# A change to a kernel

A Trainium2 kernel in raw Bass. Each change is traced through the code before it is run; then its result is given, and at the end why.

## The inputs

From the reference program:

~~~python
kernel_name = 'mk_gps_d1_gnn_r8_1ba78e'
~~~

The reference program's inputs, by name, type and shape:

~~~text
x: float32 [1250, 1024]
src: int32 [20000]
dst: int32 [20000]
L0_gnn_W_self0: float32 [1024, 1024]
L0_gnn_W_neigh0: float32 [1024, 1024]
L0_gnn_b0: float32 [1024]
L0_gnn_W_self1: float32 [1024, 1024]
L0_gnn_W_neigh1: float32 [1024, 1024]
L0_gnn_b1: float32 [1024]
L0_mix_Wq: float32 [1024, 1024]
L0_mix_bq: float32 [1024]
L0_mix_Wk: float32 [1024, 1024]
L0_mix_bk: float32 [1024]
L0_mix_Wv: float32 [1024, 1024]
L0_mix_bv: float32 [1024]
L0_mix_Wo: float32 [1024, 1024]
L0_mix_bo: float32 [1024]
L0_ffn_w_gate: float32 [384, 1024]
L0_ffn_w_up: float32 [384, 1024]
L0_ffn_w_down: float32 [1024, 384]
~~~

## The kernel

This version passes the check below. Parts that the changes do not touch are left out, as marked.

~~~python
from contextlib import ExitStack
import concourse.bass as bass
from concourse import mybir
F32 = mybir.dt.float32
F16 = mybir.dt.float16
I32 = mybir.dt.int32
ALU = mybir.AluOpType
ACT = mybir.ActivationFunctionType
AX = mybir.AxisListType
ABSMAX = bass.bass_isa.ReduceOp.max
P = 128
MAGIC = 1.5 * 2.0 ** 23
XSCALE = 1024.0
S_H, MAX_S, S_FW, Q_X, Q_U, Q_G, Q_GS, Q_O, S_DN, TMP, TMP2, DFAC, INV_O, INV_S = (
    0, 1, 2, 4, 6, 8, 10, 12, 14, 16, 18, 20, 21, 22)
WO_, WN0, WN1, WS1 = range(4)
X2, MG, MGS, MU, MO = range(5)
class Steps:
    def __init__(self, eng, sem):
        self.eng, self.sem, self.k = eng, sem, 0
    def __call__(self, ins):
        self.k += 1
        ins.then_inc(self.sem, 1)
        self.eng.wait_ge(self.sem, self.k)
def build(nc, x, src, dst, Ws0, Wn0, b0, Ws1, Wn1, b1, Wq, bq, Wk, bk, Wv, bv, Wo, bo, wgate, wup, wdown, out):
    N, D = x.shape
    E = src.shape[0]
    I = wup.shape[0]
    KC = D // P
    NT = 10
    TP = N // NT
    NP = N + 6
    ET, EP = 160, E // 160
    EH = ET // 2
    NPC = 8
    CPP = ET // NPC
    CELLS = P * 12240
    NZ = 6
    IC = I // P
    BLK = 32
    NBLK = D // BLK
    NF = 3 * IC
    HD = D // 2
    NR = 4
    NCOLS = [(a, min(a + 512, N)) for a in range(0, N, 512)]
    FCOLS = [(a, a + 2 * TP) for a in range(0, N, 2 * TP)]
    NR_F = len(FCOLS)
    UG = [(m, r) for m in (1, 0) for r in range(NR_F)]
    OCOLS = [(0, TP), (TP, 4 * TP), (4 * TP, N)]
    assert E % ET == 0 and D % P == 0 and I % P == 0 and N % NT == 0 and EP == TP and (N + 3) * N <= CELLS
    ctx = ExitStack()
    with ctx:
        top = [16512]
        def region(nbytes):
            at = top[0]
            top[0] += -(-nbytes // 32) * 32
            assert top[0] <= 229312, top[0]
            return at
        def size(shape, dt):
            n = 4 if dt in (F32, I32) else 2
            for s in shape[1:]:
                n *= s
            return n
        def sb(name, shape, dt, offset=None):
            if offset is None:
                offset = region(size(shape, dt))
            return nc.alloc_sbuf_tensor_at(name, shape, dt, offset=offset)
        class Area:
            def __init__(self, at, end):
                self.at, self.end = at, end
            def __call__(self, name, shape, dt):
                t = nc.alloc_sbuf_tensor_at(name, shape, dt, offset=self.at)
                self.at += -(-size(shape, dt) // 64) * 64
                assert self.at <= self.end, (name, self.at - self.end)
                return t
        RA = region(40192)
        RB = region(40960)
        RC = region(40960)
        RD = region(NT * NP * 2)
        RF = region(NR * 4096)
        RE = region(2 * 16384)
        RG = region(10240)
        RZ = top[0]
        xnT = sb("xnT", [P, KC, 2, NP], F16, RA)
        hT = sb("hT", [P, KC, 2, NP], F16, RA)
        x2nT = sb("x2nT", [P, KC, N], F32, RA)
# ... lines 87 to 89 left out
        VT = sb("VT", [P, KC, 2, NP], F16, RB)
        P16 = sb("P16", [P, NT, 2, D], F16, RB)
        codeT = sb("codeT", [P, KC, 2, N], F16, RB)
        whl = sb("whl", [P, 4, 2, KC, P], F16, RC)
        T = sb("T", [P, 2, N], F32, RC + 16384)
# ... lines 95 to 97 left out
        AT = sb("AT", [P, NT, NP], F16, RD)
        raw = sb("raw", [P, NR, D], F32, RF)
        xs2 = sb("xs2", [P, 2, D], F32, RF)
        U = sb("U", [P, IC * N], F32, RD)
        G = sb("G", [P, IC * N], F32, RD + 15008)
# ... lines 103 to 131 left out
        bias = const("bias", [P, 4, KC], F32)
# ... lines 133 to 149 left out
        sv = const("sv", [P, 24], F32)
        kv = const("kv", [P, 4], F32)
        omax = const("omax", [P, 3, NR_F * IC], F32)
        neg_magic = const("neg_magic", [P, 1], F32)
        pos_magic = const("pos_magic", [P, 1], F32)
# ... lines 155 to 162 left out
        s_ug = const("s_ug", [P, NF], F32)
# ... lines 164 to 169 left out
        ps = ctx.enter_context(nc.psum_tensor("ps", [P, 4096], F32))
        ps16 = ps[:, :].bitcast(F16)
        def bank(b, n=1):
            return ps[:, b * 512:(b + n) * 512]
        def acc(par):
            return ps[:, par * 1536:par * 1536 + 1536]
        s_scr = nc.dram_tensor("s_scratch", (D, N), F32, kind="Internal").ap()
        diag_scr = nc.dram_tensor("diag_scratch", (P * (P + 1),), F32, kind="Internal").ap()
        key_scr = nc.dram_tensor("key_scratch", (E,), F32, kind="Internal").ap()
        at_scr = [nc.dram_tensor(f"at_scratch{b}", (CELLS, 1), F32, kind="Internal").ap() for b in range(2)]
        w_scr = nc.dram_tensor("w_scratch", (NF, P, 2 * D), F16, kind="Internal").ap()
        def sem(name):
            return ctx.enter_context(nc.semaphore(name))
# ... lines 183 to 219 left out
        fw_max, fw_all, fw_s, fw_hi, fwt_done, fwt_free = (
            sem(n) for n in ("fw_max", "fw_all", "fw_s", "fw_hi", "fwt_done", "fwt_free"))
        ag1_done, ag1_half, ag1_free = sem("ag1_done"), sem("ag1_half"), sem("ag1_free")
        v2_ok, std2_ok, ln2_ok, xs2_ok, xt2_done, xt2_free = (
            sem(n) for n in ("v2_ok", "std2_ok", "ln2_ok", "xs2_ok", "xt2_done", "xt2_free"))
        qx_ok, s_ug_ok, c_lin, c_hi, c_lo = (sem(n) for n in ("qx_ok", "s_ug_ok", "c_lin", "c_hi", "c_lo"))
        ug_done, ug_free = sem("ug_done"), [sem("ug_free0"), sem("ug_free1")]
        g_step, g_round, gs_step, gs_round, u_step, u_round, o_step, o_round = (
            sem(n) for n in ("g_step", "g_round", "gs_step", "gs_round", "u_step", "u_round", "o_step", "o_round"))
        gate_ok, sig_ok, o_code, o_hi, o_lo = (sem(n) for n in ("gate_ok", "sig_ok", "o_code", "o_hi", "o_lo"))
        dn_done, dn_free = sem("dn_done"), sem("dn_free")
        def acc_of(c):
            return acc(c % 2)
        def turned_to(t):
            return bank(6 if t % 2 == 0 else 4, 2)
        NORMED = ((0, 2), (2, 5), (5, 8), (8, NT))
        TOGETHER = [(0, 0, 2), (0, 2, 6)] + [(g, 0, 4) for g in range(1, KC)]
        def sums_of(n):
            g, a, b = TOGETHER[n]
            at_n = bank(3) if n == 0 else bank(7)[:, 8 * (n % 2):8 * (n % 2) + 8]
            return at_n[:, a:b]
        def w_sums_of(w):
            return bank(7)[:, 32 + KC * w:32 + KC * (w + 1)]
        XW = (Wq, Wk, Wv, Ws0)
        MW = {WN0: Wn0, WO_: Wo, WN1: Wn1, WS1: Ws1}
        BQ, BK, BV, B0 = range(4)
        ring, at = [], {}
        def enter(*entry):
            at[entry] = len(ring)
            ring.append(entry)
# ... lines 250 to 261 left out
        def behind(n, t, *entry):
            enter(*entry)
            jobs.setdefault((n, t), []).append(entry)
# ... lines 265 to 287 left out
        def landed(eng, r):
            eng.wait_ge(raw_in[r % NR], 16 * (r // NR + 1))
        def worked(eng, r):
            eng.wait_ge(raw_free[r % NR], r // NR + 1)
        def ffn_chunk(j):
            if j < IC:
                return wdown.rearrange("(t p) i -> p t i", p=P)[:, :, j * P:(j + 1) * P]
            m, b = divmod(j - IC, IC)
            return (wup, wgate)[m][b * P:(b + 1) * P, :].rearrange("p (k n) -> p k n", n=P)
        DEG_TILE = 33
        W_SUMS = {9: WN0, 29: WN1, 40: WS1}
        HALVES = ((WO_, 0), (WO_, 1), (WN0, 0), (WN0, 1), (WN1, 0), (WN1, 1), (WS1, 0), (WS1, 1))
        def half_bank(i):
            return bank((i + 5) % 6)
        def ag1_banks(t, h, n=1):
            return bank(2 * ((t + 1) % 3) + h, n)
        PART_TILE = {13 + 2 * s: s for s in range(NT)}
        def part_of(s):
            return (1, s) if s < 6 else (0, s - 6)
        def half_index(w, part):
            return HALVES.index((w, part))
        def w9(j, *of):
            return w_last[:, of[0], of[1]] if j == NF - 1 else w8[:, j, of[0], of[1]]
        SPLIT = TP // 16 * 16
        def load_rows(sp, tile, of, t, done):
            if t + 1 < NT:
                sp.dma_start(tile[:, t, :], of[t * TP:t * TP + P, :]).then_inc(done, 32)
            else:
                sp.dma_start(tile[:SPLIT, t, :], of[t * TP:t * TP + SPLIT, :]).then_inc(done, 16)
                sp.dma_start(tile[SPLIT:TP, t, :], of[t * TP + SPLIT:(t + 1) * TP, :]).then_inc(done, 16)
        def chunks(buf):
            return buf[:, :].rearrange("p (c n) -> p c n", c=IC)
        def cols(c):
            return slice(c * N, (c + 1) * N)
        def rows(t):
            return slice(t * TP, (t + 1) * TP)
        block = ctx.enter_context(nc.Block())
        @block.sync
        def _(sp):
# ... lines 327 to 356 left out
            with nc.allow_non_contiguous_dma(reason="biases, a feature on each partition"):
                for n, b in enumerate((bq, bk, bv, b0)):
                    sp.dma_start(bias[:, n, :], b.rearrange("(k p) -> p k", p=P)).then_inc(bias_in, 16)
            ahead = [NR]
            def load_ahead(n):
                for _ in range(n):
                    if ahead[0] < len(ring):
                        load(ahead[0])
                        ahead[0] += 1
            def load_keys(p):
                if p >= 2:
                    sp.wait_ge(key_used, p - 1)
                sp.dma_start(key_b[:, p % 2, :],
                             key_scr[p * CPP * EP:(p + 1) * CPP * EP].partition_broadcast(P)).then_inc(key_in[p % 2], 16)
# ... lines 371 to 376 left out
            def store_s(g):
                sp.wait_ge(xn_free[1], 2 * g + 2)
                sp.dma_start(s_scr[g * P:(g + 1) * P, :], (S_a, S_b)[g % 2][:, :]).then_inc(s_out[g % 2], 16)
# ... lines 380 to 395 left out
            def after_tile(n, t):
                load_ahead(len(jobs.get((n, t), ())))
            def reload_s(g):
                if g == 0:
                    sp.wait_ge(mm_free, 20)
                elif g == 1:
                    sp.wait_ge(mm_done, 40)
                else:
                    sp.wait_ge(t_ok, g - 1)
                sp.dma_start((S_b, S_c)[g % 2][:, :], s_scr[g * P:(g + 1) * P, :]).then_inc(s_in[g % 2], 16)
# ... lines 406 to 449 left out
        def _(pool):
            steps = Steps(pool, pool_step)
            pool.memset(ones32[:, :], 1.0).then_inc(pads_set, 1)
            pool.memset(neg_magic[:, :], -MAGIC)
            pool.memset(pos_magic[:, :], MAGIC)
            pool.memset(ones16[:, :], 1.0)
            pool.memset(xnT[:, :, :, N:NP], 0.0)
            pool.memset(amax2[:, :, :], 0.0)
            steps(pool.memset(ident16[:, :], 0.0))
            pool.affine_select(out=ident16[:, :], in_=ident16[:, :], compare_op=ALU.not_equal, fill=1.0,
                               base=0, pattern=[[-1, P]], channel_multiplier=1)
            steps(pool.memset(once[:, :], 1.0))
            pool.affine_select(out=once[:, :], in_=once[:, :], compare_op=ALU.is_ge, fill=256.0,
                               base=0, pattern=[[1, EP]], channel_multiplier=-1)
            pool.iota(spare_c[:, :], pattern=[[1, 1]], base=N * N, channel_multiplier=1,
                      allow_small_or_imprecise_dtypes=True).then_inc(pads_set, 1)
            pool.memset(zeros[:, :], 0.0).then_inc(zeros_set, 1)
            def whole(e):
                pool.wait_ge(all_max, e + 1)
                pool.partition_all_reduce(ag[:, e:e + 1], am[:, e:e + 1], P, ABSMAX).then_inc(all_done, 1)
            def ffn_max(j):
                pool.wait_ge(fw_max, j + 1)
                pool.partition_all_reduce(ag_fw[:, j:j + 1], am_fw[:, j:j + 1], P, ABSMAX).then_inc(fw_all, 1)
            pool.wait_ge(zeros_set, 1)
            pool.wait_ge(x_in[NT - 1], 32)
            landed(pool, at["chunk", 0, 3])
            for b in range(2):
                for h in range(NZ):
                    pool.dma_start(at_scr[b].rearrange("(h p c) o -> h p (c o)", h=NZ, p=P)[h],
                                   zeros[:, :]).then_inc(zero_out[b], 16)
            for c in range(ET):
                if c % CPP == 0:
                    pool.wait_ge(cell_ok, c // CPP + 1)
                if c < 2:
                    pool.wait_ge(zero_out[c], 16 * NZ)
                else:
                    pool.wait_ge(scattered[c % 2], 16 * (c // 2))
                pool.indirect_dma_start(
                    out=at_scr[c % 2][:, :], out_offset=bass.IndirectOffsetOnAxis(ap=cell[:, c:c + 1], axis=0),
                    in_=copies[:, c:c + 1], in_offset=None, bounds_check=CELLS - 1, oob_is_err=True,
                    compute_op=ALU.add).then_inc(scattered[c % 2], 16)
            pool.wait_ge(b1_in, 16)
            for t in range(NT):
                pool.wait_ge(mm_free, NT + t + 1)
                pool.tensor_tensor(x_acc[:TP, t, :], x_acc[:TP, t, :], b1_b[:TP, :], ALU.add).then_inc(b1_ok, 1)
            for j in range(NF):
                ffn_max(j)
            for e in (X2, MG, MGS, MU, MO):
                whole(e)
        @block.scalar
        def _(act):
            steps = Steps(act, act_step)
            act.wait_ge(diag_set, 1)
            act.dma_start(diag_scr.rearrange("(p c) -> p c", p=P), diagonal[:, :]).then_inc(diag_out, 16)
            act.wait_ge(diag_out, 16)
            act.dma_start(ident32[:, :], diag_scr[0:P * P].rearrange("(p c) -> p c", p=P)).then_inc(ident_in, 16)
            def deviations(n):
                a, b = NORMED[n]
                act.wait_ge(var_ok, b)
                act.activation(ln[:TP, 1, a:b], ln[:TP, 0, a:b], ACT.Sqrt).then_inc(std_ok, 1)
            def xn_tile(t):
                act.wait_ge(ln_ok, 1 + [a <= t < b for a, b in NORMED].index(True))
                if t >= 2:
                    act.wait_ge(xt_done, t - 1)
                act.activation(xs[:TP, t % 2, :], x_all[:TP, t, :], ACT.Identity, bias=ln[:TP, 3, t:t + 1],
                               scale=ln[:TP, 0, t:t + 1]).then_inc(xs_ok, 1)
            def turned_hi(t):
                act.wait_ge(xt_done, t + 1)
                if t == 0:
                    act.wait_ge(pads_set, 2)
                act.activation(xnT[:, :, 0, rows(t)], turned_to(t).rearrange("p (k n) -> p k n", n=P)[:, :, 0:TP],
                               ACT.Copy).then_inc(xt_hi, 1)
# ... lines 522 to 538 left out
            def chunk_hi(g, i):
                c = 4 * g + i
                act.wait_ge(scale_ok, g + 2 if g > 0 else 1 + i // 2)
                if g > 0:
                    act.wait_ge(xn_done, c - 3)
                act.activation(whl[:, i, 0, :, :].rearrange("p k n -> p (k n)"), raw[:, at["chunk", g, i] % NR, :], ACT.Copy,
                               scale=sc[:, g % 2, i:i + 1]).then_inc(w_hi, 1)
            def half_hi(w, part, j):
                r = at["half", w, part, j]
# ... lines 548 to 563 left out
            def ffn_hi(j):
                r = at["ffn", j]
                act.wait_ge(fw_s, j + 1)
                if j > 0:
                    act.wait_ge(fwt_done, j)
                act.activation(fw16[:, 0, :, :].rearrange("p k n -> p (k n)"), raw[:, r % NR, :], ACT.Copy,
                               scale=sv[:, S_FW:S_FW + 1]).then_inc(fw_hi, 1)
            def job(entry):
                kind, *of = entry
# ... lines 573 to 583 left out
            def v_high(g):
                act.wait_ge(v_ready, g + 1)
                act.activation(VT[:, g, 0, 0:N], Qs[:, :], ACT.Copy).then_inc(v_hi, 1)
            def s_out_tile(g):
                act.wait_ge(xn_done, 4 * g + 4)
                if g >= 2:
                    act.wait_ge(s_out[g % 2], 16 * (g // 2))
                act.activation((S_a, S_b)[g % 2][:, :], acc_of(4 * g + 3)[:, 0:N], ACT.Identity,
                               bias=bias[:, B0, g:g + 1],
                               scale=inv[:, g % 2, 3:4]).then_inc(xn_free[1], 1)
            deviations(0)
            xn_tile(0)
# ... lines 596 to 625 left out
            for g in range(KC):
# ... lines 627 to 630 left out
                act.activation(Qs[:, :], acc_of(4 * g)[:, 0:N], ACT.Identity,
                               bias=bias[:, BQ, g:g + 1], scale=inv[:, par, 0:1]).then_inc(xn_free[0], 1)
                if g + 1 < KC:
                    norms(g + 2, range(4) if g > 0 else (2, 3))
# ... lines 635 to 640 left out
                act.activation(T[:, 0, :], acc_of(4 * g + 1)[:, 0:N], ACT.Identity,
                               bias=bias[:, BK, g:g + 1], scale=inv[:, par, 1:2]).then_inc(xn_free[1], 1)
                act.wait_ge(k_min, g + 1)
                act.activation(T[:, 1, :], T[:, 1, :], ACT.Exp).then_inc(k_exp, 1)
# ... lines 645 to 657 left out
            def behind_tile(i):
                for entry in jobs.get(divmod(i, NT), ()):
                    job(entry)
            for i in range(20):
# ... lines 662 to 664 left out
                behind_tile(i)
            def p_high(i, scale):
                h, t = divmod(i % 20, NT)
                act.wait_ge(mm_done, i + 1)
                act.activation(P16[:TP, t, 0, h * HD:(h + 1) * HD], half_bank(i)[:TP, :], ACT.Copy,
                               scale=scale).then_inc(p_hi, 1)
            for i in range(20, 40):
                p_high(i, 2.0 ** -15)
# ... lines 673 to 682 left out
            def second_norm(t):
                act.wait_ge(ln2_ok, t + 1)
                if t >= 2:
                    act.wait_ge(xt2_done, t - 1)
                act.activation(xs2[:TP, t % 2, :], x_acc[:TP, t, :], ACT.Identity, bias=ln[:TP, 3, t:t + 1],
                               scale=ln[:TP, 2, t:t + 1]).then_inc(xs2_ok, 1)
            def turned_x2(t):
                act.wait_ge(xt2_done, t + 1)
                act.activation(x2nT[:, :, rows(t)],
                               bank(6, 2).rearrange("p (k n) -> p k n", n=P)[:, :, 0:TP],
                               ACT.Copy).then_inc(xt2_free, 1)
            def code_high(r):
                a, b = FCOLS[r]
                act.wait_ge(c_lin, r + 1)
                act.activation(codeT[:, :, 0, a:b], x2nT[:, :, a:b], ACT.Identity,
                               bias=neg_magic[:, :]).then_inc(c_hi, 1)
            for t in range(NT):
                act.wait_ge(v2_ok, t + 1)
                act.activation(ln[:TP, 1, t:t + 1], ln[:TP, 0, t:t + 1], ACT.Sqrt).then_inc(std2_ok, 1)
                second_norm(t)
                if t + 1 < NT:
                    turned_x2(t)
            code_high(0)
            turned_x2(NT - 1)
            for r in range(1, NR_F):
                code_high(r)
            def ug_out(n):
                m, r = UG[n]
                lo, hi = FCOLS[r]
                act.wait_ge(ug_done, n + 1)
                for b in range(IC):
                    last = act.activation((U, G)[m][:, b * N + lo:b * N + hi],
                                          acc(n % 2)[:, b * 512:b * 512 + hi - lo],
                                          ACT.Copy, scale=s_ug[:, IC + IC * m + b:IC + IC * m + b + 1])
                last.then_inc(ug_free[n % 2], 1)
            act.wait_ge(s_ug_ok, 1)
            for n in range(NR_F):
                ug_out(n)
            def round_code(buf, s, sem_out):
                act.activation(buf, buf, ACT.Identity, bias=pos_magic[:, :], scale=sv[:, s + 1:s + 2]).then_inc(sem_out, 1)
            act.wait_ge(g_step, 1)
            for c in range(1, IC):
                round_code(G[:, cols(c)], Q_G, g_round)
            for c in range(IC):
                act.wait_ge(gate_ok, c + 1)
                steps(act.activation(Sg[:, cols(c)], G[:, cols(c)], ACT.Sigmoid))
                act.activation(Sg[:, cols(c)], Sg[:, cols(c)], ACT.Identity, bias=pos_magic[:, :],
                               scale=65536.0).then_inc(sig_ok, 1)
                ug_out(NR_F + c)
            act.wait_ge(gs_step, 1)
            for c in range(1, IC):
                round_code(G[:, cols(c)], Q_GS, gs_round)
            ug_out(2 * NR_F - 2)
            ug_out(2 * NR_F - 1)
            act.wait_ge(u_step, 1)
            for c in range(1, IC):
                round_code(U[:, cols(c)], Q_U, u_round)
            act.wait_ge(o_step, 1)
            for r, (a, b) in enumerate(OCOLS):
                if r == 0:
                    act.wait_ge(o_code, 1)
                else:
                    act.activation(chunks(G)[:, :, a:b], chunks(G)[:, :, a:b], ACT.Identity, bias=pos_magic[:, :],
                                   scale=sv[:, Q_O + 1:Q_O + 2]).then_inc(o_round, 1)
                    act.wait_ge(o_round, r)
                act.activation(o16[:, :, 0, a:b], chunks(G)[:, :, a:b], ACT.Identity,
                               bias=neg_magic[:, :]).then_inc(o_hi, 1)
        @block.tensor
        def _(pe):
            pe.wait_ge(ident_in, 16)
            def turn_xn(t):
                pe.wait_ge(xs_ok, t + 1)
                if t >= 2:
                    pe.wait_ge(xt_free, t - 1)
                for k in range(KC):
                    mm = pe.transpose(turned_to(t)[:, k * P:k * P + TP], xs[:TP, t % 2, k * P:(k + 1) * P],
                                      ident32[:TP, :TP])
                mm.then_inc(xt_done, 1)
            def sums(n):
                g, a, b = TOGETHER[n]
                pe.wait_ge(squares_ok, n + 1)
                if n == 0:
                    pe.wait_ge(pads_set, 1)
                elif n >= 3:
                    pe.wait_ge(scale_ok, n - 1)
                pe.matmul(sums_of(n), ones32[:, :], nq[:, g % 2, a:b], start=True, stop=True).then_inc(sums_ok, 1)
            def w_sums(w):
                worked(pe, at["norm", w, KC - 1])
                pe.matmul(w_sums_of(w), ones32[:, :], mw[:, w, :], start=True, stop=True).then_inc(w_sums_ok, 1)
            def columns(c, n, k0=0, k1=KC):
                i = c % 4
                a, b = NCOLS[n]
                for k in range(k0, k1):
                    for wp, ap in ((0, 0), (0, 1), (1, 0)):
                        mm = pe.matmul(acc_of(c)[:, a:b], whl[:, i, wp, k, :], xnT[:, k, ap, a:b],
                                       start=(k == 0 and wp == 0 and ap == 0), stop=(k == KC - 1 and wp == 1))
                return mm
            def product(c):
                i = c % 4
                worked(pe, at["chunk", c // 4, i])
                if c >= 2:
                    pe.wait_ge(xn_free[c % 2], c // 2)
                for k in range(KC):
                    for wp, ap in ((0, 0), (0, 1), (1, 0)):
                        for a, b in NCOLS:
                            mm = pe.matmul(acc_of(c)[:, a:b], whl[:, i, wp, k, :], xnT[:, k, ap, a:b],
                                           start=(k == 0 and wp == 0 and ap == 0), stop=(k == KC - 1 and wp == 1))
                mm.then_inc(xn_done, 1)
            def degrees(a, b):
                for s in range(NT):
                    for c in range(a, b, 512):
                        d = min(c + 512, b)
                        mm = pe.matmul(bank(6, 2)[:, c - a:d - a], ones16[:TP, :], AT[:TP, s, c:d],
                                       start=(s == 0), stop=(s == NT - 1))
                mm.then_inc(deg_done, 1)
# ... lines 798 to 834 left out
            def turn_ffn(j):
                r = at["ffn", j]
                worked(pe, r)
                if j == 0:
                    pe.wait_ge(so_ok, WS1 + 1)
                else:
                    pe.wait_ge(fwt_free, j)
                for part in range(2):
                    for k in range(KC):
                        o = 6 * 1024 + part * D + k * P
                        mm = pe.transpose(ps16[:, o:o + P], fw16[:, part, k, :], ident16[:, :])
                mm.then_inc(fwt_done, 1)
# ... lines 847 to 903 left out
            def turn_x2(t):
                pe.wait_ge(xs2_ok, t + 1)
                if t == 0:
                    pe.wait_ge(fwt_free, NF)
                else:
                    pe.wait_ge(xt2_free, t)
                for k in range(KC):
                    mm = pe.transpose(bank(6, 2)[:, k * P:k * P + TP], xs2[:TP, t % 2, k * P:(k + 1) * P],
                                      ident32[:TP, :TP])
                mm.then_inc(xt2_done, 1)
            for t in range(NT):
# ... lines 915 to 918 left out
                for h in range(2):
                    for s in range(NT):
                        for part in range(2):
                            mm = pe.matmul(ag1_banks(t, h), AT[:TP, s, t * TP:t * TP + P],
                                           P16[:TP, s, part, h * HD:(h + 1) * HD],
                                           start=(s == 0 and part == 0), stop=(s == NT - 1 and part == 1))
                    if h == 0 and t == NT - 1:
                        mm.then_inc(ag1_half, 1)
                mm.then_inc(ag1_done, 1)
                if t > 0:
                    turn_x2(t - 1)
            pe.wait_ge(ag1_free, NT + 1)
            for n, (m, r) in enumerate(UG):
                if n == 1:
                    turn_x2(NT - 1)
                lo, hi = FCOLS[r]
                pe.wait_ge(c_lo, r + 1)
                if n >= 2:
                    pe.wait_ge(ug_free[n % 2], n // 2)
                for b in range(IC):
                    if r == 0:
                        pe.wait_ge(w9_in[IC + IC * m + b], 16)
                    for k in range(KC):
                        for wp, ap in ((0, 0), (0, 1), (1, 0)):
                            mm = pe.matmul(acc(n % 2)[:, b * 512:b * 512 + hi - lo],
                                           w9(IC + IC * m + b, wp, slice(k * P, (k + 1) * P)),
                                           codeT[:, k, ap, lo:hi], start=(k == 0 and wp == 0 and ap == 0),
                                           stop=(k == KC - 1 and wp == 1))
                mm.then_inc(ug_done, 1)
            pe.wait_ge(ug_free[0], NR_F)
            pe.wait_ge(ug_free[1], NR_F)
            for j in range(IC):
                pe.wait_ge(w9_in[j], 16)
# ... lines 952 to 967 left out
        def _(dve):
# ... lines 969 to 971 left out
            def x_stats(t):
                dve.wait_ge(x_in[t], 32)
                for h in range(2):
                    last = dve.bn_stats(stats2[:TP, h, :], x_all[:TP, t, h * HD:(h + 1) * HD])
                steps(last)
                steps(dve.bn_aggr(mv[:TP, t, :], stats2[:TP, :, :].rearrange("p a b -> p (a b)")))
                dve.tensor_scalar(ln[:TP, 0, t:t + 1], mv[:TP, t, 1:2], 1e-5, None, ALU.add).then_inc(var_ok, 1)
            def x_scale(n):
                a, b = NORMED[n]
                dve.wait_ge(std_ok, n + 1)
                steps(dve.reciprocal(ln[:TP, 2, a:b], ln[:TP, 1, a:b]))
                steps(dve.tensor_scalar(ln[:TP, 0, a:b], ln[:TP, 2, a:b], XSCALE, None, ALU.mult))
                dve.scalar_tensor_tensor(ln[:TP, 3, a:b], mv[:TP, a:b, 0], -1.0, ln[:TP, 0, a:b], ALU.mult,
                                         ALU.mult).then_inc(ln_ok, 1)
            def pow2(to, of, tmp, top=8192.0):
                steps(dve.tensor_scalar(tmp, of, 1e-30, None, ALU.max))
                steps(dve.tensor_scalar(tmp.bitcast(I32), tmp.bitcast(I32), 0x7F800000, 0x7F800000,
                                        ALU.bitwise_and, ALU.bitwise_xor))
                steps(dve.tensor_scalar(to, tmp, top, None, ALU.mult))
            def pow2_norm(to, of, tmp):
                steps(dve.tensor_scalar(tmp, of, 1e-30, None, ALU.max))
                steps(dve.tensor_scalar(tmp.bitcast(I32), tmp.bitcast(I32), 1, 0x007FFFFF,
                                        ALU.logical_shift_right, ALU.bitwise_or))
                steps(dve.tensor_scalar(tmp.bitcast(I32), tmp.bitcast(I32), 0x7FFFFFFF, None, ALU.bitwise_xor))
                steps(dve.tensor_scalar(to, tmp, 2.0 ** -50, None, ALU.mult))
# ... lines 997 to 1010 left out
            def chunk_lo(g, i):
                c = 4 * g + i
                dve.wait_ge(w_hi, c + 1)
                dve.scalar_tensor_tensor(whl[:, i, 1, :, :].rearrange("p k n -> p (k n)"), raw[:, at["chunk", g, i] % NR, :],
                                         sc[:, g % 2, i:i + 1], whl[:, i, 0, :, :].rearrange("p k n -> p (k n)"),
                                         ALU.mult, ALU.subtract).then_inc(raw_free[at["chunk", g, i] % NR], 1)
            def turned_lo(t):
                dve.wait_ge(xt_hi, t + 1)
                dve.tensor_tensor(xnT[:, :, 1, rows(t)], turned_to(t).rearrange("p (k n) -> p k n", n=P)[:, :, 0:TP],
                                  xnT[:, :, 0, rows(t)], ALU.subtract).then_inc(xt_free, 1)
            def cells(p):
                if p == 0:
# ... lines 1023 to 1036 left out
            def counts(s):
                q, k = part_of(s)
                if s == 6:
                    dve.wait_ge(at_ok, 6)
                dve.wait_ge(parts_in[q], 32 * (k + 1))
                dve.tensor_tensor(AT[:, s, 0:N], parts[q][:, 0, 0:N], parts[q][:, 1, 0:N], ALU.add).then_inc(at_ok, 1)
                if s == NT - 1:
                    dve.memset(AT[:, :, N:NP], 0.0).then_inc(at_ok, 1)
# ... lines 1045 to 1078 left out
            def degrees(a, b, n):
                dve.wait_ge(deg_done, n)
                dve.tensor_scalar(dinvb[:, a:b], bank(6, 2)[:, 0:b - a], 1.0, None, ALU.max).then_inc(deg_free, 1)
            def q_part(g):
                dve.wait_ge(xn_free[0], 2 * g + 1)
                dve.tensor_scalar(T[:, 1, :], Qs[:, :], 0.0, None, ALU.min).then_inc(q_min, 1)
                dve.wait_ge(q_exp, g + 1)
                steps(dve.tensor_scalar(T[:, 1, :], T[:, 1, :], 1.0, 1.0, ALU.subtract, ALU.add))
                steps(dve.scalar_tensor_tensor(Qs[:, :], Qs[:, :], 0.0, T[:, 1, :], ALU.max, ALU.add))
            def k_part(g):
                dve.wait_ge(xn_free[1], 2 * g + 1)
                dve.tensor_scalar(T[:, 1, :], T[:, 0, :], 0.0, None, ALU.min).then_inc(k_min, 1)
                dve.wait_ge(k_exp, g + 1)
                steps(dve.tensor_scalar(T[:, 1, :], T[:, 1, :], 1.0, 1.0, ALU.subtract, ALU.add))
                steps(dve.scalar_tensor_tensor(T[:, 0, :], T[:, 0, :], 0.0, T[:, 1, :], ALU.max, ALU.add,
                                               accum_out=kv[:, 0:1]))
                steps(dve.tensor_scalar(T[:, 1, :], Qs[:, :], kv[:, 0:1], 1e-6, ALU.mult, ALU.add))
                dve.reciprocal(T[:, 1, 0:640], T[:, 1, 0:640])
            def v_part(g):
                dve.wait_ge(xn_done, 4 * g + 3)
                dve.scalar_tensor_tensor(T[:, 0, :], acc_of(4 * g + 2)[:, 0:N], inv[:, g % 2, 2:3], T[:, 0, :], ALU.mult,
                                         ALU.mult, accum_out=kv[:, 1:2]).then_inc(xn_free[0], 1)
                dve.reciprocal(T[:, 1, 640:N], T[:, 1, 640:N])
                dve.wait_ge(xn_free[0], 2 * g + 2)
                steps(dve.scalar_tensor_tensor(kv[:, 2:3], kv[:, 0:1], bias[:, BV, g:g + 1], kv[:, 1:2],
                                               ALU.mult, ALU.add))
                steps(dve.tensor_scalar(kv[:, 3:4], kv[:, 2:3], sV[:, g:g + 1], None, ALU.mult))
                dve.scalar_tensor_tensor(Qs[:, :], Qs[:, :], kv[:, 3:4], T[:, 1, :], ALU.mult,
                                         ALU.mult).then_inc(v_ready, 1)
            def v_low(g):
                dve.wait_ge(v_hi, g + 1)
                dve.tensor_tensor(VT[:, g, 1, 0:N], Qs[:, :], VT[:, g, 0, 0:N], ALU.subtract).then_inc(v_lo, 1)
            def weight_scale(w):
                dve.wait_ge(w_sums_ok, w + 1)
# ... lines 1113 to 1142 left out
            def ffn_split(j):
# ... lines 1144 to 1148 left out
                steps(dve.tensor_reduce(am1[:, :], bm[:, :], AX.X, ALU.max))
                dve.tensor_tensor(am_fw[:, j:j + 1], am_fw[:, j:j + 1], am1[:, :], ALU.max).then_inc(fw_max, 1)
                steps(dve.tensor_scalar(bs[:, :], bm[:, :], 1 / 7.0, 1e-12, ALU.mult, ALU.max))
                steps(dve.reciprocal(bi[:, :], bs[:, :]))
# ... lines 1153 to 1160 left out
                dve.scalar_tensor_tensor(fw16[:, 1, :, :].rearrange("p k n -> p (k n)"), flat,
                                         sv[:, S_FW:S_FW + 1], fw16[:, 0, :, :].rearrange("p k n -> p (k n)"),
                                         ALU.mult, ALU.subtract).then_inc(raw_free[r % NR], 1)
            def ffn_turned(j):
                dve.wait_ge(fwt_done, j + 1)
                if j > 0:
                    dve.wait_ge(wst_out, 16 * j)
                dve.tensor_copy(wst[:, :, :].rearrange("p s d -> p (s d)"),
                                ps16[:, 6 * 1024:8 * 1024]).then_inc(fwt_free, 1)
            scaled = set()
            def job(entry):
                kind, *of = entry
                if kind == "half":
                    if of[0] not in scaled:
                        scaled.add(of[0])
                        weight_scale(of[0])
                    half_lo(*of)
                elif kind == "ffn":
                    ffn_split(*of)
# ... lines 1180 to 1205 left out
            def turned(i):
                if i - 1 in turn_at:
                    ffn_turned(turn_at[i - 1])
            def behind_tile(i):
                for entry in jobs.get(divmod(i, NT), ()):
                    job(entry)
            def mix_in(i):
                dve.wait_ge(mm_done, i + 1)
                dve.wait_ge(bo_in, 16)
                b = half_bank(i)[:TP, :]
                h = i // NT
                dve.scalar_tensor_tensor(b, b, sv[:TP, INV_O:INV_O + 1], bo_b[:TP, h * HD:(h + 1) * HD], ALU.mult,
                                         ALU.add).then_inc(m1_ok, 1)
            def mix_out(i):
                h, t = divmod(i, NT)
                to = x_acc[:TP, t, h * HD:(h + 1) * HD]
                dve.wait_ge(gelu_ok, i + 1)
                dve.wait_ge(xacc_in[t], 32)
                dve.tensor_tensor(to, half_bank(i)[:TP, :], to, ALU.add).then_inc(mm_free, 1)
# ... lines 1225 to 1231 left out
            mix_out(19)
            def p_low(i, scale):
                h, t = divmod(i % 20, NT)
                at_p = slice(h * HD, (h + 1) * HD)
                dve.wait_ge(p_hi, i - 19)
                dve.scalar_tensor_tensor(P16[:TP, t, 1, at_p], half_bank(i)[:TP, :], scale, P16[:TP, t, 0, at_p],
                                         ALU.mult, ALU.subtract).then_inc(mm_free, 1)
            for i in range(20, 40):
                p_low(i, 2.0 ** -15)
# ... lines 1241 to 1263 left out
            def h_low(g):
                dve.wait_ge(hh_ok, g + 1)
                dve.scalar_tensor_tensor(hT[:, g, 1, 0:N], Tg[:, g % 2, :], 0.0, hT[:, g, 0, 0:N], ALU.max,
                                         ALU.subtract).then_inc(hl_ok, 1)
            for g in range(KC):
                dve.wait_ge(ag_done, g + 1)
                if g == 0:
                    dve.memset(hT[:, :, :, N:NP], 0.0)
                par = (g + 1) % 2
                dve.tensor_tensor(Tg[:, g % 2, :], acc(par)[:, 0:N], dinvb[:, :], ALU.mult).then_inc(ag_free[par], 1)
                dve.wait_ge(ag_free[par], g // 2 + 1)
                dve.wait_ge(s_in[g % 2], 16 * (g // 2 + 1))
# ... lines 1276 to 1279 left out
                if g >= KC - IC:
                    r = at["down", g - (KC - IC)]
                    landed(dve, r)
                    dve.tensor_reduce(am3[:, g - (KC - IC):g - (KC - IC) + 1], raw[:, r % NR, :], AX.X, ALU.max,
                                      apply_absolute_value=True).then_inc(raw_free[r % NR], 1)
                if g + 1 < KC:
                    h_low(g)
# ... lines 1287 to 1311 left out
                def add_mean(h, n):
                    part = x_acc[:TP, t, h * HD:(h + n) * HD]
                    return dve.scalar_tensor_tensor(part, ag1_banks(t, h, n)[:TP, :], dcol[:TP, t:t + 1], part,
                                                    ALU.mult, ALU.add)
# ... lines 1316 to 1348 left out
            steps(dve.tensor_tensor(amax2[:TP, :, 0:NT], amax2[:TP, :, 0:NT],
                                    ln[:TP, 3, :].unsqueeze(1).to_broadcast([TP, 2, NT]), ALU.add))
            def whole_max(e, of, axes=AX.X):
                dve.tensor_reduce(am[:, e:e + 1], of, axes, ALU.max, apply_absolute_value=True).then_inc(all_max, 1)
                dve.wait_ge(all_done, e + 1)
            def code_step(e, of, s, times, sem_out, axes=AX.X):
                whole_max(e, of, axes)
                steps(dve.tensor_scalar(sv[:, s:s + 1], ag[:, e:e + 1], 1 / 32767.0, 1e-12 * times, ALU.mult, ALU.max))
                dve.reciprocal(sv[:, s + 1:s + 2], sv[:, s:s + 1]).then_inc(sem_out, 1)
                dve.wait_ge(sem_out, 1)
            def code(buf, s, rounded=False):
                if not rounded:
                    steps(dve.tensor_scalar(buf, buf, sv[:, s + 1:s + 2], MAGIC, ALU.mult, ALU.add))
            code_step(X2, amax2[:, :, 0:NT], Q_X, 1.0, qx_ok, AX.XY)
            def code_lin(r):
                a, b = FCOLS[r]
                dve.wait_ge(xt2_free, 2 * (r + 1))
                dve.tensor_scalar(x2nT[:, :, a:b], x2nT[:, :, a:b], sv[:, Q_X + 1:Q_X + 2], MAGIC, ALU.mult,
                                  ALU.add).then_inc(c_lin, 1)
            def code_low(r):
                a, b = FCOLS[r]
                dve.wait_ge(c_hi, r + 1)
                dve.scalar_tensor_tensor(codeT[:, :, 1, a:b], x2nT[:, :, a:b], MAGIC, codeT[:, :, 0, a:b],
                                         ALU.subtract, ALU.subtract).then_inc(c_lo, 1)
            code_lin(0)
            dve.tensor_scalar(s_ug[:, :], i_fw[:, :], sv[:, Q_X:Q_X + 1], None, ALU.mult).then_inc(s_ug_ok, 1)
            for r in range(NR_F):
                if r + 1 < NR_F:
                    code_lin(r + 1)
                code_low(r)
            def max_of(buf, c):
                return dve.tensor_reduce(omax[:, 2, c:c + 1], buf[:, cols(c)], AX.X, ALU.max,
                                         apply_absolute_value=True)
            def ug_max(n):
                m, r = UG[n]
                lo, hi = FCOLS[r]
                dve.wait_ge(ug_free[n % 2], n // 2 + 1)
                return dve.tensor_reduce(omax[:, m, IC * r:IC * (r + 1)], chunks((U, G)[m])[:, :, lo:hi], AX.X,
                                         ALU.max, apply_absolute_value=True)
            for n in range(NR_F):
                last = ug_max(n)
            steps(last)
            code_step(MG, omax[:, 1, :], Q_G, 1.0, g_step)
# ... lines 1392 to 1399 left out
            for c in range(IC):
                dve.wait_ge(sig_ok, c + 1)
                steps(dve.tensor_scalar(Sg[:, cols(c)], Sg[:, cols(c)], MAGIC + 65535.0, MAGIC, ALU.min, ALU.max))
                steps(dve.scalar_tensor_tensor(G[:, cols(c)], Sg[:, cols(c)], MAGIC, G[:, cols(c)], ALU.subtract,
                                               ALU.mult))
                last = max_of(G, c)
                ug_max(NR_F + c)
            steps(last)
            code_step(MGS, omax[:, 2, 0:IC], Q_GS, 65536.0, gs_step)
            for c in range(IC):
                if c > 0:
                    dve.wait_ge(gs_round, c)
                code(G[:, cols(c)], Q_GS, rounded=c > 0)
                steps(dve.tensor_scalar(G[:, cols(c)], G[:, cols(c)], MAGIC, None, ALU.subtract))
            ug_max(2 * NR_F - 2)
            steps(ug_max(2 * NR_F - 1))
            code_step(MU, omax[:, 0, :], Q_U, 1.0, u_step)
            steps(dve.tensor_scalar(sv[:, TMP:TMP + 1], sv[:, Q_GS:Q_GS + 1], sv[:, Q_U:Q_U + 1], 1 / 65536.0,
                                    ALU.mult, ALU.mult))
            steps(dve.tensor_scalar(sv[:, TMP2:TMP2 + 1], sv[:, TMP:TMP + 1], 1 / 32767.0, None, ALU.mult))
            for c in range(IC):
                if c > 0:
                    dve.wait_ge(u_round, c)
                code(U[:, cols(c)], Q_U, rounded=c > 0)
                steps(dve.scalar_tensor_tensor(G[:, cols(c)], U[:, cols(c)], MAGIC, G[:, cols(c)], ALU.subtract,
                                               ALU.mult))
                last = max_of(G, c)
            steps(last)
            whole_max(MO, omax[:, 2, 0:IC])
            steps(dve.tensor_scalar(sv[:, Q_O:Q_O + 1], ag[:, MO:MO + 1], sv[:, TMP2:TMP2 + 1], 1e-12,
                                    ALU.mult, ALU.max))
            steps(dve.reciprocal(sv[:, TMP2:TMP2 + 1], sv[:, Q_O:Q_O + 1]))
            dve.tensor_scalar(sv[:, Q_O + 1:Q_O + 2], sv[:, TMP2:TMP2 + 1], sv[:, TMP:TMP + 1], None,
                              ALU.mult).then_inc(o_step, 1)
            dve.wait_ge(o_step, 1)
            def o_low(r):
                a, b = OCOLS[r]
                dve.wait_ge(o_hi, r + 1)
                dve.scalar_tensor_tensor(o16[:, :, 1, a:b], chunks(G)[:, :, a:b], MAGIC, o16[:, :, 0, a:b],
                                         ALU.subtract, ALU.subtract).then_inc(o_lo, 1)
            a, b = OCOLS[0]
            dve.tensor_scalar(chunks(G)[:, :, a:b], chunks(G)[:, :, a:b], sv[:, Q_O + 1:Q_O + 2], MAGIC, ALU.mult,
# ... lines 1442 to 1451 left out
_INS = ["x", "src", "dst", "L0_gnn_W_self0", "L0_gnn_W_neigh0", "L0_gnn_b0", "L0_gnn_W_self1",
        "L0_gnn_W_neigh1", "L0_gnn_b1", "L0_mix_Wq", "L0_mix_bq", "L0_mix_Wk", "L0_mix_bk", "L0_mix_Wv",
        "L0_mix_bv", "L0_mix_Wo", "L0_mix_bo", "L0_ffn_w_gate", "L0_ffn_w_up", "L0_ffn_w_down"]
_OUTS = [((1250, 1024), "float32")]
def kernel(**inputs):
# ... lines 1457 to 1462 left out
    for name in _INS:
        a = _np.ascontiguousarray(inputs[name])
        arrays[f"in_{name}_dram"] = a
        args.append(nc.dram_tensor(f"in_{name}_dram", a.shape, _mybir.dt.from_np(a.dtype), kind="ExternalInput").ap())
    for i, (shape, dtype) in enumerate(_OUTS):
        dt = _mybir.dt.from_np(_np.dtype(dtype))
        args.append(nc.dram_tensor(f"out_{i}_dram", shape, dt, kind="ExternalOutput").ap())
# ... lines 1470 to 1474 left out
~~~

## The check

Each version is built for the chip and then run in the instruction-level simulator with its race detector on. The run must end, and the outputs must be finite and agree with the reference within bounds. A version can fail by a data race, a semaphore race, a deadlock, NaN or inf, wrong values, a read of memory that it has not written, or a refusal by the build. The simulator fills memory that was never written with NaN and refuses most reads of bytes that still belong to an earlier tile. The race detector takes semaphore waits and drains, with what follows from them, as order. Queue order serves between TensorE's matmuls and transposes, except in the row-tile case below; on another engine it does not order a compute instruction's write after an earlier compute instruction's read, whatever the distance. It also counts as data races, when nothing orders them, two engines on one PSUM bank and 32-partition quadrant, reads included; two matmuls from different row tiles of one tiling mode into one bank and quadrant; and two Pool instructions in which different Q7 cores both read or both write the same 16 partitions, the cores being counted from each operand's start partition. A wait on an engine's compute instruction covers its earlier compute instructions. Most reads of SBUF or PSUM bytes last written under another tensor's name are refused, padding included.

## Change 1, to the kernel above

~~~diff
--- before.py
+++ after.py
@@ -46,6 +46,7 @@
     FCOLS = [(a, a + 2 * TP) for a in range(0, N, 2 * TP)]
     NR_F = len(FCOLS)
     UG = [(m, r) for m in (1, 0) for r in range(NR_F)]
+    PIECES = [(0, 0, KC // 2), (0, KC // 2, KC)] + [(r, 0, KC) for r in range(1, NR_F)]
     OCOLS = [(0, TP), (TP, 4 * TP), (4 * TP, N)]
     assert E % ET == 0 and D % P == 0 and I % P == 0 and N % NT == 0 and EP == TP and (N + 3) * N <= CELLS
     ctx = ExitStack()
@@ -226,6 +227,7 @@
         ug_done, ug_free = sem("ug_done"), [sem("ug_free0"), sem("ug_free1")]
         g_step, g_round, gs_step, gs_round, u_step, u_round, o_step, o_round = (
             sem(n) for n in ("g_step", "g_round", "gs_step", "gs_round", "u_step", "u_round", "o_step", "o_round"))
+        u_last = sem("u_last")
         gate_ok, sig_ok, o_code, o_hi, o_lo = (sem(n) for n in ("gate_ok", "sig_ok", "o_code", "o_hi", "o_lo"))
         dn_done, dn_free = sem("dn_done"), sem("dn_free")
         def acc_of(c):
@@ -494,8 +496,13 @@
                 pool.tensor_tensor(x_acc[:TP, t, :], x_acc[:TP, t, :], b1_b[:TP, :], ALU.add).then_inc(b1_ok, 1)
             for j in range(NF):
                 ffn_max(j)
-            for e in (X2, MG, MGS, MU, MO):
+            for e in (X2, MG, MGS, MU):
                 whole(e)
+            c = IC - 1
+            pool.wait_ge(u_round, 1)
+            pool.scalar_tensor_tensor(G[:, cols(c)], U[:, cols(c)], MAGIC, G[:, cols(c)], ALU.subtract,
+                                      ALU.mult).then_inc(u_last, 1)
+            whole(MO)
         @block.scalar
         def _(act):
             steps = Steps(act, act_step)
@@ -691,10 +698,11 @@
                 act.activation(x2nT[:, :, rows(t)],
                                bank(6, 2).rearrange("p (k n) -> p k n", n=P)[:, :, 0:TP],
                                ACT.Copy).then_inc(xt2_free, 1)
-            def code_high(r):
+            def code_high(n):
+                r, k0, k1 = PIECES[n]
                 a, b = FCOLS[r]
-                act.wait_ge(c_lin, r + 1)
-                act.activation(codeT[:, :, 0, a:b], x2nT[:, :, a:b], ACT.Identity,
+                act.wait_ge(c_lin, n + 1)
+                act.activation(codeT[:, k0:k1, 0, a:b], x2nT[:, k0:k1, a:b], ACT.Identity,
                                bias=neg_magic[:, :]).then_inc(c_hi, 1)
             for t in range(NT):
                 act.wait_ge(v2_ok, t + 1)
@@ -702,10 +710,11 @@
                 second_norm(t)
                 if t + 1 < NT:
                     turned_x2(t)
-            code_high(0)
+            for n in range(3):
+                code_high(n)
             turned_x2(NT - 1)
-            for r in range(1, NR_F):
-                code_high(r)
+            for n in range(3, len(PIECES)):
+                code_high(n)
             def ug_out(n):
                 m, r = UG[n]
                 lo, hi = FCOLS[r]
@@ -735,7 +744,7 @@
             ug_out(2 * NR_F - 2)
             ug_out(2 * NR_F - 1)
             act.wait_ge(u_step, 1)
-            for c in range(1, IC):
+            for c in (IC - 1, *range(1, IC - 1)):
                 round_code(U[:, cols(c)], Q_U, u_round)
             act.wait_ge(o_step, 1)
             for r, (a, b) in enumerate(OCOLS):
@@ -932,13 +941,16 @@
                 if n == 1:
                     turn_x2(NT - 1)
                 lo, hi = FCOLS[r]
-                pe.wait_ge(c_lo, r + 1)
+                if r > 0:
+                    pe.wait_ge(c_lo, r + 2)
                 if n >= 2:
                     pe.wait_ge(ug_free[n % 2], n // 2)
                 for b in range(IC):
                     if r == 0:
                         pe.wait_ge(w9_in[IC + IC * m + b], 16)
                     for k in range(KC):
+                        if n == 0 and b == 0 and k % (KC // 2) == 0:
+                            pe.wait_ge(c_lo, k // (KC // 2) + 1)
                         for wp, ap in ((0, 0), (0, 1), (1, 0)):
                             mm = pe.matmul(acc(n % 2)[:, b * 512:b * 512 + hi - lo],
                                            w9(IC + IC * m + b, wp, slice(k * P, (k + 1) * P)),
@@ -1360,22 +1372,24 @@
                 if not rounded:
                     steps(dve.tensor_scalar(buf, buf, sv[:, s + 1:s + 2], MAGIC, ALU.mult, ALU.add))
             code_step(X2, amax2[:, :, 0:NT], Q_X, 1.0, qx_ok, AX.XY)
-            def code_lin(r):
+            def code_lin(n):
+                r, k0, k1 = PIECES[n]
                 a, b = FCOLS[r]
                 dve.wait_ge(xt2_free, 2 * (r + 1))
-                dve.tensor_scalar(x2nT[:, :, a:b], x2nT[:, :, a:b], sv[:, Q_X + 1:Q_X + 2], MAGIC, ALU.mult,
+                dve.tensor_scalar(x2nT[:, k0:k1, a:b], x2nT[:, k0:k1, a:b], sv[:, Q_X + 1:Q_X + 2], MAGIC, ALU.mult,
                                   ALU.add).then_inc(c_lin, 1)
-            def code_low(r):
+            def code_low(n):
+                r, k0, k1 = PIECES[n]
                 a, b = FCOLS[r]
-                dve.wait_ge(c_hi, r + 1)
-                dve.scalar_tensor_tensor(codeT[:, :, 1, a:b], x2nT[:, :, a:b], MAGIC, codeT[:, :, 0, a:b],
+                dve.wait_ge(c_hi, n + 1)
+                dve.scalar_tensor_tensor(codeT[:, k0:k1, 1, a:b], x2nT[:, k0:k1, a:b], MAGIC, codeT[:, k0:k1, 0, a:b],
                                          ALU.subtract, ALU.subtract).then_inc(c_lo, 1)
             code_lin(0)
             dve.tensor_scalar(s_ug[:, :], i_fw[:, :], sv[:, Q_X:Q_X + 1], None, ALU.mult).then_inc(s_ug_ok, 1)
-            for r in range(NR_F):
-                if r + 1 < NR_F:
-                    code_lin(r + 1)
-                code_low(r)
+            for n in range(len(PIECES)):
+                if n + 1 < len(PIECES):
+                    code_lin(n + 1)
+                code_low(n)
             def max_of(buf, c):
                 return dve.tensor_reduce(omax[:, 2, c:c + 1], buf[:, cols(c)], AX.X, ALU.max,
                                          apply_absolute_value=True)
@@ -1412,17 +1426,25 @@
                 code(G[:, cols(c)], Q_GS, rounded=c > 0)
                 steps(dve.tensor_scalar(G[:, cols(c)], G[:, cols(c)], MAGIC, None, ALU.subtract))
             ug_max(2 * NR_F - 2)
-            steps(ug_max(2 * NR_F - 1))
+            lo, hi = FCOLS[NR_F - 1]
+            dve.wait_ge(ug_done, 2 * NR_F)
+            steps(dve.tensor_reduce(omax[:, 0, IC * (NR_F - 1):], acc(1).rearrange("p (b n) -> p b n", n=512)[:, :, 0:hi - lo],
+                                    AX.X, ALU.max, apply_absolute_value=True))
+            steps(dve.tensor_tensor(omax[:, 0, IC * (NR_F - 1):], omax[:, 0, IC * (NR_F - 1):], s_ug[:, IC:2 * IC],
+                                    ALU.mult))
             code_step(MU, omax[:, 0, :], Q_U, 1.0, u_step)
             steps(dve.tensor_scalar(sv[:, TMP:TMP + 1], sv[:, Q_GS:Q_GS + 1], sv[:, Q_U:Q_U + 1], 1 / 65536.0,
                                     ALU.mult, ALU.mult))
             steps(dve.tensor_scalar(sv[:, TMP2:TMP2 + 1], sv[:, TMP:TMP + 1], 1 / 32767.0, None, ALU.mult))
             for c in range(IC):
-                if c > 0:
-                    dve.wait_ge(u_round, c)
-                code(U[:, cols(c)], Q_U, rounded=c > 0)
-                steps(dve.scalar_tensor_tensor(G[:, cols(c)], U[:, cols(c)], MAGIC, G[:, cols(c)], ALU.subtract,
-                                               ALU.mult))
+                if c + 1 < IC:
+                    if c > 0:
+                        dve.wait_ge(u_round, c + 1)
+                    code(U[:, cols(c)], Q_U, rounded=c > 0)
+                    steps(dve.scalar_tensor_tensor(G[:, cols(c)], U[:, cols(c)], MAGIC, G[:, cols(c)], ALU.subtract,
+                                                   ALU.mult))
+                else:
+                    dve.wait_ge(u_last, 1)
                 last = max_of(G, c)
             steps(last)
             whole_max(MO, omax[:, 2, 0:IC])
~~~

### Trace

1. The hunks, in order.
 - `PIECES` splits column range 0 into two halves of KC.
 - A new semaphore `u_last` is added.
 - Pool takes the last chunk's product `G = (U - MAGIC) * G`, between `whole(MU)` and `whole(MO)`.
 - ACT `code_high(n)` goes by piece, with three calls before `turned_x2(NT - 1)`.
 - ACT rounds U in the order IC-1, then 1 to IC-2.
 - PE waits on `c_lo` by piece.
 - DVE `code_lin` and `code_low` go by piece.
 - DVE replaces `ug_max(2 * NR_F - 1)` by a reduce straight from PSUM `acc(1)` after `ug_done`, then a multiply by `s_ug`.
 - The DVE chunk loop leaves the last product to Pool and waits on `u_last`.

2. Sizes. The output is 1250 by 1024, so N=1250, TP=125, D=1024 and KC=8. G sits at RD + 15008, which is 3*1250*4 rounded up to 32, so IC=3. FCOLS has 5 ranges of 250, NR_F=5, and UG has 10 entries. PIECES is (0,0,4), (0,4,8), (1,0,8), (2,0,8), (3,0,8), (4,0,8): six entries.

3. Do the pieces close a wait cycle? DVE order is lin0, lin1, low0, lin2, low1, lin3, low2, lin4, low3, lin5, low4, low5. ACT does high0, high1, high2, then `turned_x2(9)`, which needs PE's `turn_x2(9)` at n=1. PE at n=0 needs `c_lo` 1 and 2, that is low0 and low1, which need `c_hi` 2 and `xt2_free` up to 4 (lin2). ACT has made nine `xt2_free` increments before high0. PE then turns tile 9, and ACT evacuates it as increment 10. Lin5 waits `xt2_free` 10 and low3 needs `c_hi` 4; both come after PE is past n=0. No cycle.

4. Are the PE waits enough? At n=0, b=0, k=0 waits 1 and k=4 waits 2, covering k 0..3 and 4..7 of columns 0:250. At n=1, r=1 waits 3 = low2 on piece (1,0,8). At n=4, r=4 waits 6. At n=5..9 everything has already been waited for. These counts match. `code_high(n)` waits `c_lin` n+1 and `code_low(n)` waits `c_hi` n+1, each for the same slice.

5. Pool product. The operands G and U are fp32 in SBUF and the immediate is a float, so PSUM is not touched and the engine can reach both. For c=2, ACT rounds cols(2) first and raises `u_round` to 1, which Pool waits for. The last DVE writes to G[:, cols(2)] before it end in `steps`, before `u_step`, which ACT awaited before rounding, so they are ordered. DVE waits `u_last` before `max_of(G, 2)`. For c=1 DVE waits `u_round` 2, which is ACT's second rounding. All of this holds.

6. The new reduce's shapes. `omax[:, 0, 12:]` is [P,3]. `acc(1)` is 1536 columns viewed as [P,3,512], cut to 250, and reduced over X to [P,3]. Scale `s_ug[:, 3:6]` is what `ug_out` uses at m=0 (IC + b). The scale is positive, so the largest magnitude scaled afterwards equals the scaled maximum. The values are right.

7. Who else is on acc(1) at that moment? `acc(1)` is columns 1536:3072, banks 3, 4 and 5. PE's n=9 writes it and then increments `ug_done` to 10. DVE waits with `dve.wait_ge(ug_done, 2 * NR_F)`, so PE's write is ordered before the read. PE's later work waits `ug_free[1]` 5, raised by ACT.
 ACT runs `ug_out(2 * NR_F - 1)`: `act.wait_ge(ug_done, n + 1)` with n=9 is also a wait for 10, and then three activations read `acc(1)[:, b * 512:b * 512 + 250]`, the same banks 3, 4 and 5 over all 128 partitions.

8. Does something order ACT's reads against DVE's? DVE's previous wait is in `ug_max(8)`: `ug_free[0]` 5, raised by `ug_out(8)`, the ACT work just before `ug_out(9)`. The old `ug_max(9)` waited `ug_free[1]` for 9//2+1 = 5, which came only after `ug_out(9)` had read. That wait is gone and no other replaces it. On the ACT side, `ug_out(9)` waits only for `ug_done`; the next wait, `u_step`, stands behind it. So DVE and ACT read banks 3 to 5 in all four quadrants with no order between them. The Trainium skill's PSUM page says that ScalarE and VectorE reads of one bank and quadrant collide even when both only read, and that colliding readers mostly get wrong data. The check counts this pair as a data race.

9. The lost wait guarded U as well. In `ug_out(9)` ACT writes `U[:, b * N + 1000:b * N + 1250]` for b=0..2. After `code_step(MU, ...)`, DVE at c=0 runs `code(U[:, cols(0)], Q_U)` with no wait on ACT, since `u_round` is waited for only at c=1. The path through `all_max` and `all_done` runs over Pool, never ACT. So DVE's in-place access to U[:, 1000:1250] is unordered with ACT's write. A second race.

10. ACT's own round of U cols(2) after `u_step`: previously `u_step` implied that DVE had seen `ug_free[1]` 5. Now it no longer implies that `ug_out(9)` has completed, so the read of U after ACT's own write rests on queue order alone. This weakens the ordering further, but it is of the same kind.

11. Weighing. The piece split, the Pool product and the semaphore counts hold by the printed lines, and nothing seen would make the build refuse or stop the run. The unordered PSUM reads of banks 3 to 5 exist on every schedule and are met first; the U access at c=0 follows. The forecast is a data race, with the PSUM bank conflict between ACT's `ug_out(9)` and DVE's reduce as the first fault.

Verdict before the run: it fails with a data race (chance of passing: 3 in 100).

### Result

The version was refused by the build.

~~~text
ValueError: I-1256: Engine Pool is invalid for TensorScalarPtr instruction. Must be DVE. A scalar_tensor_tensor runs only on the Vector engine (DVE), and the compiler refuses the program. Use nc.vector.scalar_tensor_tensor
  line 1492, in kernel: build(nc, *args)
  line 451, in build: @block.gpsimd
  line 503, in _: pool.scalar_tensor_tensor(G[:, cols(c)], U[:, cols(c)], MAGIC, G[:, cols(c)], ALU.subtract,
~~~

## Trying a fix

The build refuses `pool.scalar_tensor_tensor`: I-1256 names engine Pool as invalid for the TensorScalarPtr instruction, which must be DVE. The change moved `G = (U - MAGIC) * G` for chunk 2 there; step 5 checked only operands and order. Pool must keep the product in a form that it can run. `tensor_tensor` already runs on Pool for `x_acc`, so a subtraction of a broadcast `pos_magic`, a completion wait and a multiplication serve. Behind the refusal stand the races of steps 7 to 10. DVE's reduce and ACT's `ug_out(9)` read banks 3 to 5 unordered; ACT has to wait for the reduce. DVE at c=0 and ACT's first U rounding both need `ug_free[1]` at 5 before touching U.

~~~diff
--- before.py
+++ after.py
@@ -228,5 +228,5 @@
         g_step, g_round, gs_step, gs_round, u_step, u_round, o_step, o_round = (
             sem(n) for n in ("g_step", "g_round", "gs_step", "gs_round", "u_step", "u_round", "o_step", "o_round"))
-        u_last = sem("u_last")
+        u_last, u_seen = sem("u_last"), sem("u_seen")
         gate_ok, sig_ok, o_code, o_hi, o_lo = (sem(n) for n in ("gate_ok", "sig_ok", "o_code", "o_hi", "o_lo"))
         dn_done, dn_free = sem("dn_done"), sem("dn_free")
@@ -501,6 +501,6 @@
             c = IC - 1
             pool.wait_ge(u_round, 1)
-            pool.scalar_tensor_tensor(G[:, cols(c)], U[:, cols(c)], MAGIC, G[:, cols(c)], ALU.subtract,
-                                      ALU.mult).then_inc(u_last, 1)
+            steps(pool.tensor_tensor(U[:, cols(c)], U[:, cols(c)], pos_magic[:, :].to_broadcast([P, N]), ALU.subtract))
+            pool.tensor_tensor(G[:, cols(c)], U[:, cols(c)], G[:, cols(c)], ALU.mult).then_inc(u_last, 1)
             whole(MO)
         @block.scalar
@@ -743,6 +743,8 @@
                 round_code(G[:, cols(c)], Q_GS, gs_round)
             ug_out(2 * NR_F - 2)
+            act.wait_ge(u_seen, 1)
             ug_out(2 * NR_F - 1)
             act.wait_ge(u_step, 1)
+            act.wait_ge(ug_free[1], NR_F)
             for c in (IC - 1, *range(1, IC - 1)):
                 round_code(U[:, cols(c)], Q_U, u_round)
@@ -1429,6 +1431,7 @@
             lo, hi = FCOLS[NR_F - 1]
             dve.wait_ge(ug_done, 2 * NR_F)
-            steps(dve.tensor_reduce(omax[:, 0, IC * (NR_F - 1):], acc(1).rearrange("p (b n) -> p b n", n=512)[:, :, 0:hi - lo],
-                                    AX.X, ALU.max, apply_absolute_value=True))
+            dve.tensor_reduce(omax[:, 0, IC * (NR_F - 1):], acc(1).rearrange("p (b n) -> p b n", n=512)[:, :, 0:hi - lo],
+                              AX.X, ALU.max, apply_absolute_value=True).then_inc(u_seen, 1)
+            dve.wait_ge(u_seen, 1)
             steps(dve.tensor_tensor(omax[:, 0, IC * (NR_F - 1):], omax[:, 0, IC * (NR_F - 1):], s_ug[:, IC:2 * IC],
                                     ALU.mult))
@@ -1437,4 +1440,5 @@
                                     ALU.mult, ALU.mult))
             steps(dve.tensor_scalar(sv[:, TMP2:TMP2 + 1], sv[:, TMP:TMP + 1], 1 / 32767.0, None, ALU.mult))
+            dve.wait_ge(ug_free[1], NR_F)
             for c in range(IC):
                 if c + 1 < IC:
~~~

Pool now issues only `tensor_tensor`, with `steps` between the write and the read of U. `u_seen` puts ACT's last PSUM read behind DVE's, and two waits for the fifth `ug_free[1]` cover U. No cycle appears: the reduce needs `ug_done` 10, which needs only the fourth `ug_free[1]`. Remaining risks are the broadcast operand on Pool, one more semaphore and a race resting on left-out lines. A pass is likely. Chance of passing: 82 in 100.

The patched version passed the check.

The pass bears out the patch as a whole; the patched version was not run on a chip. It cures the fault and keeps the PSUM reduce, but gives up the overlap of that reduce with `ug_out(9)`. No run tested the added waits alone. "Pool now issues only `tensor_tensor`" holds for this product only. "Needs only the fourth `ug_free[1]`" holds for that semaphore alone: PE's n=8 also waits for the fourth `ug_free[0]`, and the reduce stands behind `ug_max(8)`, which waits for the fifth. ACT raises these before it waits for `u_seen`, so they close no cycle.

## Why change 1 failed

Which engine may issue an instruction is a rule of its own, and here it comes from the build's message: `scalar_tensor_tensor` runs only on the Vector engine. Operands, dtypes and waits play no part in it. Before the change the last chunk's product was issued by DVE, in the loop that handles every chunk, so the rule was met. The build stops at this call, and nothing was simulated.

On a chip. The build refuses this version, so no program exists and nothing reaches a chip.

The trace in hindsight. Step 5 went wrong. It wrote "so PSUM is not touched and the engine can reach both", and so tested memory reach and waits, and assumed that Pool accepts the instruction at all. The printed kernel gave a hint, not a proof: every `scalar_tensor_tensor` in its printed lines is a `dve` call, while Pool's one printed elementwise arithmetic instruction between two tensors is `tensor_tensor`. The rule itself has to be known from the builder.

Step 11 repeated the error with "nothing seen would make the build refuse", and ranked a race first although a refusal at build comes before any simulation.

Steps 7 to 9 hold by the code: the changed reduce waits for the same `ug_done` 10 as ACT's `ug_out(9)`, and the wait for `ug_free[1]` 5 that also guarded U is gone. The patched version orders both places, and its pass agrees with that reading, but no run shows those races.

To carry over. When a change moves work to another engine, check first that the engine accepts that exact instruction, before its operands and waits; `scalar_tensor_tensor` is refused on Pool. A refusal at build ranks ahead of any race.
